# A change to a kernel

A Trainium2 kernel in Tile. Each change is traced through the code before it is run; then its result is given, and at the end why.

## The inputs

The reference program's inputs, by name, type and shape:

~~~text
L0_attn_x: float32 [8, 256, 128]
L0_attn_W_q: float32 [128, 128]
L0_attn_W_k: float32 [128, 128]
L0_attn_W_v: float32 [128, 128]
L0_ffn_Wr1: float32 [128, 64]
L0_ffn_br1: float32 [64]
L0_ffn_ln_scale: float32 [64]
L0_ffn_ln_bias: float32 [64]
L0_ffn_Wr2: float32 [64, 8]
L0_ffn_br2: float32 [8]
L0_ffn_W1: float32 [8, 128, 1024]
L0_ffn_b1: float32 [8, 1024]
L0_ffn_W2: float32 [8, 512, 128]
L0_ffn_b2: float32 [8, 128]
L1_attn_conv1_w: float32 [512, 1, 5]
L1_attn_conv1_b: float32 [512]
L1_attn_conv2_w: float32 [128, 4, 5]
L1_attn_conv2_b: float32 [128]
L1_attn_ln0_g: float32 [128]
L1_attn_ln0_b: float32 [128]
L1_attn_Wq: float32 [4, 128, 128]
L1_attn_bq: float32 [4, 128]
L1_attn_Wk: float32 [4, 128, 128]
L1_attn_bk: float32 [4, 128]
L1_attn_Wv: float32 [4, 128, 128]
L1_attn_bv: float32 [4, 128]
L1_attn_lnA_g: float32 [4, 128]
L1_attn_lnA_b: float32 [4, 128]
L1_attn_W1: float32 [128, 512]
L1_attn_b1: float32 [512]
L1_attn_W2: float32 [512, 128]
L1_attn_b2: float32 [128]
L1_attn_ln2_g: float32 [128]
L1_attn_ln2_b: float32 [128]
L1_ffn_w1_w: float32 [512, 128]
L1_ffn_w1_s: float32 [512]
L1_ffn_w2_w: float32 [512, 128]
L1_ffn_w2_s: float32 [512]
L1_ffn_h1_w: float32 [512, 512]
L1_ffn_h1_s: float32 [512]
L1_ffn_h2_w: float32 [512, 512]
L1_ffn_h2_s: float32 [512]
L1_ffn_w3_w: float32 [128, 512]
L1_ffn_w3_s: float32 [128]
~~~

## The kernel

This version passes the check below. Parts that the changes do not touch are left out, as marked.

~~~python
from contextlib import ExitStack
import numpy as np
import concourse.bass as bass
import concourse.tile as tile
from concourse import mybir
from concourse._compat import with_exitstack
from concourse.masks import make_identity
F32 = mybir.dt.float32
I32 = mybir.dt.int32
F16 = mybir.dt.float16
AF = mybir.ActivationFunctionType
ALU = mybir.AluOpType
AX = mybir.AxisListType
PSUM = bass.MemoryType.PSUM
P = 128
B, N, D = 8, 256, 128
T = B * N
NB = 4
TB = T // NB
NT = TB // P
BB = TB // N
E, F = 8, 512
FC = F // P
R = 64
L, NH = 4, 16
HD = D // NH
J, KW = 4, 5
PADN = N + KW - 1
CG = 32
NG = D // CG
SHIFT = 0.21
K = 2
NTT = T // P
UNITS = (K * T + E * (P - 1)) // P
SLOTS = UNITS * P
PAIRS, ODD = 16, 7
assert 2 * PAIRS + ODD == UNITS and ODD == E - 1
_singles = [(2 * PAIRS + i, 1) for i in range(ODD)]
_pairs = [(2 * i, 2) for i in range(PAIRS)]
TILES = _singles[:1] + sum((_pairs[3 * i : 3 * i + 3] + _singles[i + 1 : i + 2] for i in range(4)), [])
TILES += _pairs[12:] + _singles[5:]
NX = len(TILES)
AHEAD = 5
WP = {"w1": (0, 2 * F), "w2": (2 * F, 2 * F + FC * D)}
WP["b1"] = (WP["w2"][1], WP["w2"][1] + 2 * FC)
WP["b2"] = (WP["b1"][1], WP["b1"][1] + D)
WPACK = WP["b2"][1]
HALVES = np.concatenate([np.arange(0, D, 2), np.arange(1, D, 2)])
_COLS = [
    ("conv1_b", NG), ("conv2_b", 1),
    ("bq", L), ("bk", L), ("ln0_g", 1), ("ln0_b", 1), ("lnA_g", L), ("lnA_b", L), ("fb1", FC), ("fb2", 1), ("w1_s", FC), ("w2_s", FC), ("h1_s", FC), ("h2_s", FC), ("w3_s", 1),
]
_ROWS = [
    ("bv", L * D), ("ln2_g", D), ("ln2_b", D),
]
_TABS = [
    ("cosT", N), ("sinT", N), ("cos", NT * D), ("ssin", NT * D), ("heads", D), ("head", NH),
]
_MARKS = [
    ("rev", E), ("before", P), ("tile", 2), ("spare", UNITS), ("later", E * NTT), ("later2", 2 * E), ("full", E * T // P),
]
def _offsets(spec):
    at, found = 0, {}
    for name, n in spec:
        found[name] = (at, at + n)
        at += n
    return found, at
COLS, N_COLS = _offsets(_COLS)
ROWS, N_ROWS = _offsets(_ROWS)
TABS, N_TABS = _offsets(_TABS)
MARKS, N_MARKS = _offsets(_MARKS)
def _tables():
    inv = np.float32(1.0) / np.float32(10000.0) ** (np.arange(0, D, 2, dtype=np.float32) / np.float32(D))
    freqs = np.repeat(np.arange(N, dtype=np.float32)[:, None] * inv[None, :], 2, axis=-1).astype(np.float32)
    cos, sin = np.cos(freqs)[:, HALVES], np.sin(freqs)[:, HALVES]
    ssin = sin * np.where(np.arange(D) < D // 2, -1.0, 1.0).astype(np.float32)
    head = (HALVES[:, None] // HD == np.arange(NH)[None, :]).astype(np.float32)
    heads = np.repeat(head, HD, axis=1) / np.float32(N)
    def every(a):
        return np.tile(np.asarray(a, np.float32), (P, 1))
    def by_token(a):
        return np.tile(a.reshape(N // P, P, D).transpose(1, 0, 2).reshape(P, -1), (1, BB))
    parts = {
        "cosT": cos.T, "sinT": ssin.T, "cos": by_token(cos), "ssin": by_token(ssin), "heads": heads,
        "head": head / np.float32(N),
    }
    marks = {
        "rev": every(np.arange(E, 0, -1)),
        "before": np.triu(np.ones((P, P)), 1),
        "tile": np.pad(np.array([(u // 2, UNITS - u - n) for u, n in TILES]), ((0, P - NX), (0, 0))),
        "spare": K * T + np.arange(SLOTS).reshape(-1, P).T,
        "later": every(np.tile(np.arange(NTT) > 0, E)), "later2": every(np.tile(np.arange(E) > 0, 2)),
        "full": every(np.concatenate([np.tile(np.arange(h, T // P, 2) * P / N, E) for h in (1, 0)])),
    }
    tabs = np.concatenate([parts[n] for n, _ in _TABS], axis=1).astype(np.float32)
    marks = np.concatenate([marks[n] for n, _ in _MARKS], axis=1).astype(np.float32)
    token = [s * (np.arange(NTT)[None, :] * P + np.arange(P)[:, None] + 1) for s in (1, -1)]
    counts = np.concatenate([every(np.repeat(np.arange(P), K * NTT))] + token, axis=1).astype(np.float16)
    return {"tabs": tabs, "marks": marks, "counts": counts}
class Steps:
    HOP = {"PE": 170}
    def __init__(self, rings, look=0):
        self.rings = rings
        self.look = look
        self.steps, self.writers, self.users, self.tiles = [], {}, {}, {}
    def add(self, engine, cost, run, reads=(), writes=(), new=None, lag=0, bias=0, behind=()):
        i = len(self.steps)
        needs = {w for name in (*reads, *writes, *behind) for w in self.writers.get(name, ())}
        for name in {*reads, *writes}:
            self.users.setdefault(name, []).append(i)
        for name in writes:
            self.writers.setdefault(name, []).append(i)
        self.steps.append((engine, cost, run, needs, new or {}, lag, bias))
    def order(self):
        n = len(self.steps)
        rank, ahead, end = [0.0] * n, [[] for _ in range(n)], [None] * n
        for i, (_, _, _, needs, _, _, _) in enumerate(self.steps):
            for d in needs:
                ahead[d].append(i)
        for i in range(n - 1, -1, -1):
            engine, cost, _, _, _, lag, bias = self.steps[i]
            rank[i] = cost + lag + max((rank[j] for j in ahead[i]), default=0)
        missing = [len(s[3]) for s in self.steps]
        left = {name: len(u) for name, u in self.users.items()}
        over, free = {}, {}
        held = {ring: [None] * len(tiles) for ring, tiles in self.rings.items()}
        self.place = {}
        def since(name):
            return 0 if name is None else float("inf") if left[name] else over[name]
        ready, found = [i for i in range(n) if not missing[i]], []
        while ready:
            starts = {}
            for i in ready:
# ... lines 134 to 138 left out
                for ring in set(new.values()):
                    t = max(t, sorted(map(since, held[ring]))[list(new.values()).count(ring) - 1])
                if t < float("inf"):
                    starts.setdefault(engine, []).append((t, i))
            if not starts:
                raise AssertionError([(self.steps[i][0], self.steps[i][4], {r: [(n, left[n]) for n in held[r]] for r in self.steps[i][4].values()}) for i in ready])
            first = min(min(s)[0] for s in starts.values())
            t, i = max(
                ((t, i) for s in starts.values() if min(s)[0] == first for t, i in s if t <= first + self.look),
                key=lambda x: rank[x[1]] + self.steps[x[1]][6],
            )
# ... lines 150 to 153 left out
            for name, ring in new.items():
                had = held[ring]
                at = min(range(len(had)), key=lambda k: since(had[k]))
                had[at], self.place[name] = name, at
            for name in [name for name, u in self.users.items() if i in u]:
                left[name] -= 1
                over[name] = max(over.get(name, 0), end[i])
            for j in ahead[i]:
                missing[j] -= 1
                if not missing[j]:
                    ready.append(j)
        assert len(found) == n
        self.ends = end
        return found
    def trace(self):
        for i in self.order():
            _, _, run, _, new, _, _ = self.steps[i]
            for name, ring in new.items():
                self.tiles[name] = self.rings[ring][self.place[name]]
            run()
@with_exitstack
def tile_network(ctx: ExitStack, tc: tile.TileContext, a: dict, out: bass.AP):
    nc = tc.nc
    const = ctx.enter_context(tc.tile_pool(name="const", bufs=1))
    stream = ctx.enter_context(tc.tile_pool(name="stream", bufs=12))
    feat = ctx.enter_context(tc.tile_pool(name="feat", bufs=7))
    hidp = ctx.enter_context(tc.tile_pool(name="hid", bufs=5))
    small = ctx.enter_context(tc.tile_pool(name="small", bufs=6))
    psp = ctx.enter_context(tc.tile_pool(name="ps", bufs=8, space=PSUM))
    first = ctx.enter_context(ExitStack())
    once = first.enter_context(tc.tile_pool(name="once", bufs=1))
    expp = first.enter_context(tc.tile_pool(name="experts", bufs=4))
    dram = ctx.enter_context(tc.tile_pool(name="dram", bufs=1, space=bass.MemoryType.DRAM))
    tmpp = first.enter_context(tc.tile_pool(name="tmp", bufs=10))
    def res():
        return stream.tile([P, NT, D], F32, tag="res", name="res")
    def featT():
        return feat.tile([P, TB], F32, tag="featT", name="featT")
    def hidden():
        return hidp.tile([P, J * BB * PADN], F32, tag="hid", name="hid")
    def tmp():
        return tmpp.tile([P, TB], F32, tag="tmp", name="tmp")
    def ps():
        return psp.tile([P, TB], F32, tag="ps", name="ps")
    def by_tile(ap, n=NT):
        return ap.rearrange("p (i d) -> p i d", i=n)
    def load(shape, src, tag, pool=const):
        t = pool.tile(shape, F32, tag=tag, name=tag)
        nc.sync.dma_start(out=t, in_=src)
        return t
    ident = const.tile([P, P], F32, tag="ident", name="ident")
    make_identity(nc, ident)
    ones = const.tile([P, P], F32, tag="ones", name="ones")
    nc.gpsimd.memset(ones, 1.0 / N)
    shifts = const.tile([P, P], F32, tag="shifts", name="shifts")
    nc.gpsimd.memset(shifts, SHIFT)
    tiny = const.tile([P, 1], F32, tag="tiny", name="tiny")
    nc.gpsimd.memset(tiny, 1e-6)
    minus_half = const.tile([P, NT], F32, tag="minus_half", name="minus_half")
    nc.gpsimd.memset(minus_half, -0.5)
    def soon(shape, src, tag, pool=once):
        t = pool.tile(shape, F32, tag=tag, name=tag)
        nc.scalar.dma_start(out=t, in_=src)
        return t
    wqkv = soon([P, 3 * D], a["wqkv"], "wqkv")
    xTs, xs = [], []
    for blk in range(NB):
        xT = featT()
        nc.sync.dma_start(out=xT, in_=a["xT"][:, blk * TB : (blk + 1) * TB])
        xTs.append(xT)
    wr1 = soon([P, R], a["Wr1"], "wr1")
    biases = soon([P, R + E], a["biases"].partition_broadcast(P), "biases")
    wr2 = soon([2 * R, 2 * E], a["Wr2"], "wr2")
    lnr = soon([2 * R, 2], a["lnr"], "lnr")
    for blk in range(NB):
        x = res()
        nc.sync.dma_start(
            out=x, in_=a["x"][blk * TB : (blk + 1) * TB, :].rearrange("(i p) d -> p i d", p=P)
        )
        xs.append(x)
    marks = load([P, N_MARKS], a["marks"], "marks", once)
    counts = once.tile([P, (P + 1) * K * NTT], F16, tag="counts", name="counts")
    nc.sync.dma_start(out=counts, in_=a["counts"])
    cols = load([P, N_COLS], a["cols"], "cols")
    rows = load([P, N_ROWS], a["rows"].partition_broadcast(P), "rows")
# ... lines 239 to 242 left out
    fw1 = load([P, F], a["fW1"], "fw1")
    fw2 = load([P, FC, D], a["fW2"].rearrange("(c p) d -> p c d", p=P), "fw2")
    g1 = load([P, F], a["w1T"], "g1")
    g2 = load([P, F], a["w2T"], "g2")
    gh1 = load([P, FC, F], a["h1T"].rearrange("(c p) o -> p c o", p=P), "gh1")
    gh2 = load([P, FC, F], a["h2T"].rearrange("(c p) o -> p c o", p=P), "gh2")
    g3 = load([P, FC, D], a["w3T"].rearrange("(c p) o -> p c o", p=P), "g3")
    def col(name, i=0):
        at = COLS[name][0] + i
        return cols[:, at : at + 1]
    def row(name, i=0, n=None):
        at, end = ROWS[name]
        n = n or end - at
        return rows[:, at + i * n : at + (i + 1) * n]
    def tab(name):
        return tabs[:, TABS[name][0] : TABS[name][1]]
    def mark(name):
        return marks[:, MARKS[name][0] : MARKS[name][1]]
    taps1 = load([P, KW, J * CG], a["taps1"].rearrange("p (k m) -> p k m", k=KW), "taps1")
    taps2 = load([P, NG, KW, CG], a["taps2"].rearrange("p (g k c) -> p g k c", g=NG, k=KW), "taps2")
    def root(src, n, op, scalar):
        r = small.tile([P, n], F32, tag="root", name="root", bufs=12)
        nc.gpsimd.tensor_scalar(r, src, scalar, None, op)
        nc.gpsimd.tensor_tensor(r, r, minus_half[:, :n], ALU.pow)
        return r
    def moments(src):
        mv = small.tile([P, NT, 2], F32, tag="mv", name="mv")
        stats = small.tile([P, NT, 6], F32, tag="stats", name="stats")
        for i in range(NT):
            nc.vector.bn_stats(stats[:, i, :], src[:, i, :])
        for i in range(NT):
            nc.vector.bn_aggr(mv[:, i, :], stats[:, i, :])
        return mv
    def dense(w, src, n_in=1):
        p = ps()
        for c in range(n_in):
            nc.tensor.matmul(p, lhsT=w(c), rhs=src(c), start=(c == 0), stop=(c == n_in - 1))
        return p
    x1 = dram.tile([T, D], F32, tag="x1", name="x1")
    logits = once.tile([P, NB * NT, E], F32, tag="logits", name="logits")
    tiles = NT // BB
    wide = [P, NTT, E]
    def every(name):
        return once.tile([P, NTT, E], F32, tag=name, name=name)
    def each(name):
        return once.tile([P, NTT], F32, tag=name, name=name)
    key, rest = every("key"), every("rest")
    tops = once.tile([P, K, NTT, E], F32, tag="tops", name="tops")
    taken = once.tile([P, E, NTT], F32, tag="taken", name="taken")
    best = [each(f"best{k}") for k in range(K)]
    km, den = each("km"), each("den")
    share = [const.tile([P, NTT], F32, tag=f"share{k}", name=f"share{k}") for k in range(K)]
# ... lines 295 to 297 left out
        def spread(v):
            return v[:, at].unsqueeze(2).to_broadcast(wide)
# ... lines 300 to 313 left out
    cw = once.tile([P, R], F32, tag="cw", name="cw")
    nc.vector.scalar_tensor_tensor(cw, pc[:, :R], -float(N) / D, wr1, ALU.mult, ALU.add)
    for rows_of in (cw, biases[:, :R]):
        total = small.tile([P, 1], F32, tag="total", name="total")
# ... lines 318 to 320 left out
    nc.scalar.activation(once.tile([P, 1], F32, tag="warm", name="warm"), ones[:, 0:1], AF.Gelu_apprx_tanh)
    opening = Steps({"ps": [ps() for _ in range(8)]}, 150)
    def first_layer(blk):
        xT, x, w = xTs[blk], xs[blk], {}
        qkv = hidden()[:, : NT * 3 * D].rearrange("p (i s d) -> p i s d", i=NT, s=3)
        sq, sk = (small.tile([P, NT], F32, tag=f"sum{n}", name=f"sum{n}") for n in "qk")
        def do(engine, cost, run, reads="", writes="", later=0, new=""):
            def of(names):
                return [f"{n}.{blk}" for n in names.split()]
            opening.add(
                engine, cost, run, of(reads), of(writes) + of(new), {name: "ps" for name in of(new)}, bias=(0, -2500, -5500, -7500)[blk] - later
            )
        def T(name):
            return opening.tiles[f"{name}.{blk}"]
        def junk():
            return once.tile([P, D], F32, tag="junk", name="junk", bufs=4)
        for i in range(NT):
            def project(i=i):
                nc.tensor.matmul(T(f"pq{i}")[:, : 3 * D], lhsT=xT[:, i * P : (i + 1) * P], rhs=wqkv, start=True, stop=True)
            do("PE", 640, project, new=f"pq{i}")
            do("ACT", 480, lambda i=i: nc.scalar.copy(
                qkv[:, i].rearrange("p s d -> p (s d)"), T(f"pq{i}")[:, : 3 * D]), f"pq{i}", f"qkv{i}")
            if (blk, i) in ((2, 0), (2, 1), (2, 2), (2, 3), (3, 0), (3, 1), (3, 2), (3, 3)):
                do("ACT", 480, lambda i=i: nc.scalar.activation(
                    junk(), T(f"pq{i}")[:, D : 2 * D], AF.Square, scale=float(N) ** 0.5, accum_out=sk[:, i : i + 1]
                ), f"pq{i}", f"sk{i}")
            else:
                do("DVE", 370, lambda i=i: nc.vector.tensor_tensor_reduce(
                    junk(), qkv[:, i, 1, :], qkv[:, i, 1, :], float(N), 0.0, ALU.mult, ALU.add, sk[:, i : i + 1]
                ), f"qkv{i}", f"sk{i}")
            do("ACT", 480, lambda i=i: nc.scalar.activation(
                junk(), T(f"pq{i}")[:, :D], AF.Square, scale=float(N) ** 0.5, accum_out=sq[:, i : i + 1]), f"pq{i}", f"sq{i}")
        def keep(name, value):
            w[name] = value
# ... lines 355 to 357 left out
        def keys_values():
            w["kv"] = by_tile(tmp())
            nc.vector.tensor_mul(w["kv"], qkv[:, :, 1, :], qkv[:, :, 2, :])
        do("DVE", 690, keys_values, tiles_of(f"qkv{i}" for i in range(NT)), "kv")
        def sums():
            for b in range(BB):
                for i in range(tiles):
                    n = b * tiles + i
                    nc.tensor.matmul(
                        T("feats")[:, b * D : (b + 1) * D], lhsT=w["rk"][:, n : n + 1].to_broadcast([P, P]), rhs=w["kv"][:, n, :],
                        start=(i == 0), stop=(i == tiles - 1),
                    )
        do("PE", 1050, sums, "rk kv", new="feats")
        def attend():
            w["s"] = by_tile(tmp())
            for b in range(BB):
                at = slice(b * tiles, (b + 1) * tiles)
                nc.vector.tensor_mul(
                    w["s"][:, at, :], qkv[:, at, 0, :], T("feats")[:, b * D : (b + 1) * D].unsqueeze(1).to_broadcast([P, tiles, D])
                )
        do("DVE", 740, attend, "feats", "qf")
        def residual():
            for i in range(NT):
                s = w["s"][:, i, :]
                nc.vector.scalar_tensor_tensor(s, s, w["rq"][:, i : i + 1], x[:, i, :], ALU.mult, ALU.add)
# ... lines 383 to 385 left out
        def turned_s():
            for i in range(NT):
                nc.tensor.transpose(T("p")[:, i * P : (i + 1) * P], w["s"][:, i, :], ident)
        do("PE", 600, turned_s, "s", new="p")
        def copied():
            w["sT"] = featT()
            nc.scalar.copy(w["sT"], T("p"))
        do("ACT", 570, copied, "p", "sT")
        def router():
            for i in range(NT):
                nc.tensor.matmul(T("pr")[:, i * R : (i + 1) * R], lhsT=w["sT"][:, i * P : (i + 1) * P], rhs=cw, start=True, stop=True)
        do("PE", 1000, router, "sT", new="pr")
        def shifted():
            w["shift"] = small.tile([P, NT], F32, tag="shift", name="shift")
            nc.gpsimd.tensor_scalar(w["shift"], w["mv"][:, :, 0], -1.0, None, ALU.mult)
            nc.gpsimd.tensor_tensor(w["shift"], w["shift"], w["rstd"], ALU.mult)
        do("POOL", 440, shifted, "mv rstd", "shift", later=0)
        def normed():
            xs[blk] = res()
            for i in range(NT):
                nc.scalar.activation(
                    xs[blk][:, i, :], w["s"][:, i, :], AF.Identity, bias=w["shift"][:, i : i + 1], scale=w["rstd"][:, i : i + 1]
                )
        do("ACT", 1700, normed, "s shift", "x1", later=0)
        do("SP", 600, lambda: nc.sync.dma_start(
            out=x1[blk * TB : (blk + 1) * TB, :].rearrange("(i p) d -> p i d", p=P), in_=xs[blk]), "x1", "x1out")
        def scaled():
            w["h"] = tmp()[:, : NT * R].rearrange("p (i r) -> p i r", i=NT)
            for i in range(NT):
                nc.vector.scalar_tensor_tensor(
                    w["h"][:, i, :], T("pr")[:, i * R : (i + 1) * R], w["rstd"][:, i : i + 1], biases[:, :R], ALU.mult, ALU.add)
# ... lines 417 to 419 left out
        def scaled2():
            w["hn"] = tmp()[:, : NT * R]
            nc.vector.tensor_mul(
                w["hn"].rearrange("p (i r) -> p i r", i=NT), w["h"], w["rstd2"].unsqueeze(2).to_broadcast([P, NT, R])
            )
        do("DVE", 410, scaled2, "h rstd2", "hn")
        def turned():
            for i in range(NT // 2):
                at = slice(i * P, (i + 1) * P)
                nc.tensor.transpose(T("pT")[:, at], w["hn"][:, at], ident)
        do("PE", 450, turned, "hn", new="pT")
        def gelu():
            w["hT"] = tmp()[:, : NT // 2 * P]
            nc.scalar.activation(w["hT"], T("pT")[:, : NT // 2 * P], AF.Gelu_apprx_tanh, bias=lnr[:, 1:2], scale=lnr[:, 0:1])
        do("ACT", 500, gelu, "pT", "hT")
        def choices():
            for i in range(0, NT, 2):
                nc.tensor.matmul(
                    T("pl")[:, i * E : (i + 2) * E], lhsT=w["hT"][:, i // 2 * P : (i // 2 + 1) * P], rhs=wr2, start=True, stop=True
                )
# ... lines 440 to 445 left out
    for part in range(1):
# ... lines 447 to 450 left out
        )
    with tc.manual_schedule():
        opening.trace()
    def busy(p):
        return nc.tensor.matmul(p, lhsT=ident, rhs=tab("cos"), start=True, stop=True)
    with tc.manual_schedule():
        upto = once.tile([P, E, NTT], F32, tag="upto", name="upto")
# ... lines 458 to 463 left out
        nc.tensor.matmul(pc[:, E : 2 * E], lhsT=mark("before"), rhs=per_lane, start=True, stop=True)
# ... lines 465 to 467 left out
        def few(name, n=E, dt=F32):
            return once.tile([P, n], dt, tag=name, name=name)
        over = once.tile([P, 2, E, T // P // 2], F32, tag="over", name="over")
        nc.vector.tensor_tensor(
            over, mark("full").rearrange("p (h e j) -> p h e j", h=2, e=E),
            pc[:, 0:E].unsqueeze(1).unsqueeze(3).to_broadcast([P, 2, E, T // P // 2]), ALU.is_lt,
        )
        own, ends, begin = (once.tile([P, 2, E], F32, tag=n, name=n) for n in ("own", "ends", "begin"))
        base, past, leap = few("base"), few("past"), few("leap")
        nc.vector.tensor_reduce(own, over, AX.X, ALU.add)
        nc.vector.tensor_sub(own[:, 1], own[:, 1], own[:, 0])
        nc.vector.tensor_tensor_scan(
            ends.rearrange("p h e -> p (h e)"), mark("later2"), own.rearrange("p h e -> p (h e)"), 0.0, ALU.mult, ALU.add
        )
        ended = once.tile([P, 2, E], F32, tag="ended", name="ended")
        for h in range(2):
            nc.gpsimd.tensor_scalar(ended[:, h], ends[:, h], mark("tile")[:, h : h + 1], None, ALU.is_le)
        n = E
        while n > 1:
            n //= 2
            nc.gpsimd.tensor_add(ended[:, :, :n], ended[:, :, :n], ended[:, :, n : 2 * n])
        owners = few("owners", 1, I32)
        nc.gpsimd.tensor_scalar(owners, ended[:, 0, 0:1], ended[:, 1, 0:1], float(E - 1), ALU.min, ALU.min)
        nc.vector.tensor_sub(begin, ends, own)
        nc.vector.tensor_scalar(base, begin[:, 0], 2.0 * P, -1.0, ALU.mult, ALU.add)
        nc.vector.tensor_add(base, base, pc[:, E : 2 * E])
        nc.vector.tensor_add(upto, upto, base.unsqueeze(2).to_broadcast([P, E, NTT]))
        nc.vector.tensor_scalar(past, ends[:, 0], 2.0 * P, None, ALU.mult)
        nc.vector.scalar_tensor_tensor(leap, begin[:, 1], float(P), past, ALU.mult, ALU.add)
        nc.vector.tensor_scalar(leap, leap, -1.0, float((UNITS - 1) * P), ALU.mult, ALU.add)
        nc.vector.tensor_tensor(taken, upto, past.unsqueeze(2).to_broadcast([P, E, NTT]), ALU.is_ge)
        nc.vector.tensor_mul(taken, taken, leap.unsqueeze(2).to_broadcast([P, E, NTT]))
        nc.vector.tensor_add(upto, upto, taken)
        at = once.tile([P, K, NTT, E], F32, tag="at", name="at")
        nc.vector.tensor_mul(at, tops, upto.rearrange("p e i -> p i e").unsqueeze(1).to_broadcast([P, K, NTT, E]))
        slot = once.tile([P, K, NTT], F32, tag="slot", name="slot")
        nc.vector.tensor_reduce(slot, at, AX.X, ALU.add)
        slots = once.tile([P, K, NTT], I32, tag="slots", name="slots")
        nc.vector.tensor_copy(slots, slot)
        KN = K * NTT
        NC = UNITS
        hi, hi16, lo16 = few("hi", KN, I32), few("hi16", KN, F16), few("lo16", KN, F16)
        flat = slots.rearrange("p k i -> p (k i)")
        nc.vector.tensor_single_scalar(hi, flat, P.bit_length() - 1, ALU.logical_shift_right)
        nc.vector.tensor_copy(hi16, hi)
        nc.vector.scalar_tensor_tensor(lo16, hi, -float(P), flat, ALU.mult, ALU.add)
        number = counts[:, : P * KN].rearrange("p (s n) -> p s n", n=KN)
        token = counts[:, P * KN :]
        oh_lo = hidden()[:, : P * KN // 2].bitcast(F16).rearrange("p (s n) -> p s n", n=KN)
        oh_hi = once.tile([P, NC, KN], F16, tag="oh_hi", name="oh_hi")
        pt = ps()
# ... lines 519 to 530 left out
        source = const.tile([P, NC], I32, tag="source", name="source")
        size = few("size", NC)
        nc.vector.tensor_scalar(size, pt[:, :NC], -1.0, -1.0, ALU.mult, ALU.add)
        nc.vector.scalar_tensor_tensor(size, pt[:, :NC], 1.0, size, ALU.subtract, ALU.max)
        nc.vector.tensor_scalar_max(source, size, 0.0)
    with tc.manual_schedule():
        kth, spare = few("kth", NC), few("spare", NC)
        nc.vector.tensor_scalar(kth, pt[:, :NC], 0.0, float(T), ALU.is_lt, ALU.mult)
        nc.vector.scalar_tensor_tensor(spare, pt[:, :NC], 0.0, mark("spare"), ALU.is_equal, ALU.mult)
        nc.vector.tensor_add(kth, kth, spare)
        dest = const.tile([P, NC], I32, tag="dest", name="dest")
# ... lines 542 to 544 left out
        nc.scalar.activation(once.tile([P, 1], F32, tag="warm2", name="warm2"), m2[:, 0:1], AF.Gelu_apprx_tanh)
# ... lines 546 to 548 left out
    ys = dram.tile([K * T + SLOTS, D], F32, tag="ys", name="ys")
    scattered = []
    keep = tc.keep_in_program_order
    weights, rows_in, landed, featured, gate = {}, {}, {}, {}, {}
    last_load = [None]
    def part(t, name, at, n):
        return weights[t][:, WP[name][0] + at : WP[name][0] + at + n]
    def by_unit(ap, n):
        return ap.rearrange("p (j d) -> p j d", j=n)
    def fetch_weights(t):
        done = last_load[0]
        e = nc.sync.value_load(owners[t : t + 1, 0:1], min_val=0, max_val=E - 1)
        if done is not None:
            traced = [i for i in nc.cur_bb.bb.instructions if i.engine == done.engine]
            behind = traced[[i.name for i in traced].index(done.name) + 1]
            tc.add_manual_dep(
                behind, done.name,
                mybir.DependencyInfo(mybir.DependencyClass.NoSync, mybir.DependencyReason.DATA), reason="in order",
            )
        weights[t] = hidden()[:, :WPACK]
        load = nc.sync.dma_start(out=weights[t], in_=a["experts"][bass.ds(e, 1)].rearrange("o p c -> (o p) c"))
        keep(load)
        last_load[0] = load.ins
        if 2 <= t < AHEAD:
            tc.add_manual_dep(
                load.ins, landed[t - 2].ins.name,
                mybir.DependencyInfo(mybir.DependencyClass.Sync, mybir.DependencyReason.DATA), reason="rows first",
            )
    def fetch_rows(t):
        first_unit, n = TILES[t]
        rows_in[t] = expp.tile([P, 2, D], F32, tag="xg", name="xg", bufs=AHEAD)
        for j in range(n):
            u = first_unit + j
            landed[t] = nc.gpsimd.indirect_dma_start(
                out=rows_in[t][:, j, :], out_offset=None, in_=x1,
                in_offset=bass.IndirectOffsetOnAxis(ap=source[:, u : u + 1], axis=0),
            )
    def turn(t):
        xg, n = rows_in.pop(t), TILES[t][1]
        p = ps()
        for j in range(n):
            keep(nc.tensor.transpose(p[:, j * P : (j + 1) * P], xg[:, j, :], ident))
        xT = featured[t] = expp.tile([P, 2 * P], F32, tag="xT", name="xT", bufs=2)
        keep(nc.scalar.copy(xT[:, : n * P], p[:, : n * P]))
    def widen(t):
        m = TILES[t][1] * P
        xT = featured.pop(t)[:, :m]
        g = gate[t] = expp.tile([P, FC, 2 * P], F32, tag="gate", name="gate", bufs=2)
        for c in range(FC):
            p = ps()
            for half in (1, 0):
                keep(nc.tensor.matmul(
                    p[:, half * m : (half + 1) * m], lhsT=part(t, "w1", half * F + c * P, P), rhs=xT,
                    start=True, stop=True,
                ))
            gl = expp.tile([P, 2 * P], F32, tag="gl", name="gl", bufs=4)[:, :m]
            keep(nc.scalar.activation(gl, p[:, m : 2 * m], AF.Gelu_apprx_tanh, bias=part(t, "b1", FC + c, 1)))
            keep(nc.vector.scalar_tensor_tensor(g[:, c, :m], p[:, :m], part(t, "b1", c, 1), gl, ALU.add, ALU.mult))
    def narrow(t):
        g, (first_unit, n) = gate.pop(t), TILES[t]
        p = ps()
        for j in range(n):
            for c in range(FC):
                keep(nc.tensor.matmul(
                    p[:, j * D : (j + 1) * D], lhsT=g[:, c, j * P : (j + 1) * P], rhs=part(t, "w2", c * D, D),
                    start=(c == 0), stop=(c == FC - 1),
                ))
        y = expp.tile([P, 2 * D], F32, tag="y", name="y", bufs=3)
        y = by_unit(y[:, : n * D], n)
        keep(nc.vector.tensor_add(
            y, by_unit(p[:, : n * D], n), part(t, "b2", 0, D).unsqueeze(1).to_broadcast([P, n, D])
        ))
        for j in range(n):
            u = first_unit + j
            put = nc.gpsimd.indirect_dma_start(
                out=ys, out_offset=bass.IndirectOffsetOnAxis(ap=dest[:, u : u + 1], axis=0),
                in_=y[:, j, :], in_offset=None,
            )
            for other in scattered:
                tc.declare_no_dep(put.ins, other.ins, reason="disjoint rows")
            scattered.append(put)
    for t in range(2):
        fetch_weights(t)
    for t in range(AHEAD):
        fetch_rows(t)
        if t >= 2:
            fetch_weights(t)
    for t in range(NX + 2):
        steps = [(turn, t), (widen, t - 1), (narrow, t - 2)]
        if t < 4:
            steps = [steps[i] for i in ((1, 2, 0) if t < 3 else (2, 1, 0))]
        for step, tile_ in steps:
            if 0 <= tile_ < NX:
                step(tile_)
        if t >= 2:
            if t - 2 + AHEAD < NX:
                fetch_rows(t - 2 + AHEAD)
                fetch_weights(t - 2 + AHEAD)
    first.close()
    tmpp = ctx.enter_context(tc.tile_pool(name="tmp1", bufs=1))
    tiles = NT // BB
    per_batch = [P, BB, N]
    cosT = tab("cosT").unsqueeze(1).to_broadcast(per_batch)
    sinT = tab("sinT").unsqueeze(1).to_broadcast(per_batch)
    HD2 = D // 2
    halves = ((slice(0, HD2), slice(HD2, D)), (slice(HD2, D), slice(0, HD2)))
    def by_batch(ap):
        return ap.rearrange("p (b n) -> p b n", b=BB)
    def chunked(ap):
        return ap[:, : FC * TB].rearrange("p (c t) -> p c t", c=FC)
    half = const.tile([P, FC], F32, tag="half", name="half")
    both = const.tile([P, FC], F32, tag="both", name="both")
    nc.vector.tensor_scalar(half, cols[:, COLS["w1_s"][0] : COLS["w1_s"][1]], 0.5, None, ALU.mult)
    nc.vector.tensor_mul(both, half, cols[:, COLS["w2_s"][0] : COLS["w2_s"][1]])
    def stock(n, shape, tag, pool=tmpp):
        return [pool.tile(shape, F32, tag=f"{tag}{i}", name=f"{tag}{i}", bufs=1) for i in range(n)]
    plan = Steps(look=0, rings={
        "ps": [psp.tile([P, TB], F32, tag="ps", name="ps") for _ in range(8)], "tmp": stock(21, [P, TB], "t"),
        "hid": [hidp.tile([P, J * BB * PADN], F32, tag="hid", name="hid") for _ in range(5)],
        "featT": [feat.tile([P, TB], F32, tag="featT", name="featT") for _ in range(7)],
# ... lines 669 to 673 left out
    def second_layer(blk):
        def of(names):
            return [n if "." in n else f"{n}.{blk}" for n in names.split()]
        def do(engine, cost, run, reads="", writes="", lag=0, behind="", later=0, **new):
            plan.add(
                engine, cost, run, of(reads), of(writes) + of(" ".join(new)),
                {f"{n}.{blk}": ring for n, ring in new.items()}, lag, (0, -10000, -12500, -16500)[blk] - later, of(behind),
            )
        def T(name):
            return v[f"{name}.{blk}"]
        def keep_as(name, value):
            v[f"{name}.{blk}"] = value
        def moments_of(src, mv, n=NT, at=0, cost=1240, more=""):
            def run():
                m = small.tile([P, NT, 2], F32, tag="mv", name="mv")[:, :n]
                stats = small.tile([P, NT, 6], F32, tag="stats", name="stats")
                for i in range(n):
                    nc.vector.bn_stats(stats[:, i, :], by_tile(T(src))[:, at + i, :])
                for i in range(n):
                    nc.vector.bn_aggr(m[:, i, :], stats[:, i, :])
                keep_as(mv, m)
            do("DVE", cost * n // NT, run, f"{src} {more}", mv)
        def root_of(mv, r, eps, n=NT):
            do("POOL", 1350, lambda: keep_as(r, root(T(mv)[:, :, 1], n, ALU.add, eps)), mv, r)
        def shift_of(mv, r, sh):
            def run():
                shift = small.tile([P, NT], F32, tag="shift", name="shift")
                nc.gpsimd.tensor_scalar(shift, T(mv)[:, :, 0], -1.0, None, ALU.mult)
                nc.gpsimd.tensor_tensor(shift, shift, T(r), ALU.mult)
                keep_as(sh, shift)
            do("POOL", 620, run, f"{mv} {r}", sh)
        def centre(dst, src, mv, r, n=NT, at=0, cost=1120, out="", **new):
            def run():
                for i in range(n):
                    nc.vector.tensor_scalar(
                        by_tile(T(dst))[:, at + i, :], by_tile(T(src))[:, at + i, :], T(mv)[:, i, 0:1], T(r)[:, i : i + 1],
                        ALU.subtract, ALU.mult,
                    )
            do("DVE", cost * n // NT, run, f"{src} {mv} {r}" + (f" {dst}" if out else ""), out or ("" if dst in new else dst), **new)
        def scale_shift(dst, src, r, sh):
            def run():
                for i in range(NT):
                    nc.scalar.activation(
                        by_tile(T(dst))[:, i, :], by_tile(T(src))[:, i, :], AF.Identity, bias=T(sh)[:, i : i + 1],
                        scale=T(r)[:, i : i + 1],
                    )
            do("ACT", 1700, run, f"{src} {r} {sh}", dst)
        def turn(dst, src, n=NT, at=0, more="", behind=""):
            def run():
                for i in range(at, at + n):
                    nc.tensor.transpose(T(dst)[:, i * P : (i + 1) * P], T(src)[:, i * P : (i + 1) * P], ident)
            do("PE", 590 * n // NT, run, f"{src} {more}", behind=behind, **{dst: "ps"})
        def product(dst, w, src, step=0, of_=1, new=True, at=slice(0, TB)):
            def run():
                nc.tensor.matmul(T(dst)[:, at], lhsT=w(), rhs=src(), start=(step == 0), stop=(step == of_ - 1))
            return run
# ... lines 730 to 732 left out
        for h in range(parts):
            def fetch(h=h, n=n):
                for k, queue in enumerate((nc.sync, nc.scalar if blk == 0 else nc.sync)):
# ... lines 736 to 741 left out
                    if blk == 1:
                        for name in soonest:
                            tc.add_manual_dep(
# ... lines 745 to 748 left out
        for h in range(parts):
            for i in range(h * n, (h + 1) * n):
                def combine(i=i):
                    at = blk * NT + i
                    s, x = by_tile(T("s"))[:, i, :], xs[blk][:, i, :]
                    nc.vector.scalar_tensor_tensor(s, T("got")[:, i, 0, :], m1[:, at : at + 1], x, ALU.mult, ALU.add)
                    nc.vector.scalar_tensor_tensor(s, T("got")[:, i, 1, :], m2[:, at : at + 1], s, ALU.mult, ALU.add)
                do("DVE", 600, combine, f"got got{h}" + (" s" if i else ""), f"s_{h}",
                   behind="x_0.0" if blk or h else "", **({} if i else {"s": "tmp"}))
            if blk == 0 and h == parts - 1:
                do("ACT", 1500, lambda: nc.scalar.activation(
                    small.tile([P, 1], F32, tag="warm", name="warm"), T("s")[:, 0:1], AF.Gelu), f"s s_{h}", "")
            moments_of("s", f"mvc{h}", n, h * n, more=f"s_{h}")
            root_of(f"mvc{h}", f"rc{h}", 1e-5, n)
            if h == 0:
                def own():
                    keep_as("x", res().rearrange("p i d -> p (i d)"))
                do("DVE", 0, own, "", "x")
                def padded():
                    for t in (T("xp"), T("wide").rearrange("p (g b n) -> p g b n", g=NG, b=BB)):
                        nc.vector.memset(t[..., 0:2], 0.0)
                        nc.vector.memset(t[..., N + 2 : N + 4], 0.0)
                do("DVE", 200, padded, xp="xp", wide="hid")
            centre("x", "s", f"mvc{h}", f"rc{h}", n, h * n, out=f"x_{h}")
            turn(f"px{h}", "x", n, h * n, more=f"x_{h}", behind="pc_1.0" if blk == 1 else "")
            at = slice(h * per, (h + 1) * per)
            do("ACT", 600 if parts == 1 else 380, lambda h=h, at=at: nc.scalar.copy(
                T("xp")[:, at, 2 : N + 2], by_batch(T(f"px{h}"))[:, at, :]), f"px{h} xp", f"xp_{h}")
        for h in range(parts):
            def conv1(h=h):
                at = slice(h * per, (h + 1) * per)
                for k in range(KW):
                    for g in range(NG):
                        on = slice(g * CG, (g + 1) * CG)
                        nc.tensor.matmul(
                            by_batch(T(f"pg{g}"))[:, at, :], lhsT=taps1[on, k, :], rhs=T("xp")[on, at, k : k + N],
                            start=(k == 0), stop=(k == KW - 1), tile_position=(g * CG, 0),
                        )
# ... lines 787 to 791 left out
                def gelu1(g=g, at=at):
                    h1 = T("wide").rearrange("p (g b n) -> p g b n", g=NG, b=BB)
                    nc.scalar.activation(h1[:, g, at, 2 : N + 2], by_batch(T(f"pg{g}"))[:, at, :], AF.Gelu, bias=col("conv1_b", g))
                do("ACT", 640 if parts == 1 else 400, gelu1, f"pg{g} pg_{h} wide", f"hg{g}_{h}")
            def conv2(at=at):
                h1 = T("wide").rearrange("p (g b n) -> p g b n", g=NG, b=BB)
                for k in range(KW):
                    for g in range(NG):
                        nc.tensor.matmul(
                            by_batch(T("pc"))[g * CG : (g + 1) * CG, at, :], lhsT=taps2[:, g, k, :], rhs=h1[:, g, at, k : k + N],
                            start=(k == 0), stop=(k == KW - 1), tile_position=(0, g * CG),
                        )
# ... lines 804 to 814 left out
        def affine(dst, p, g, b):
            do("ACT", 770, lambda: nc.scalar.activation(T(dst), T(p), AF.Identity, bias=b, scale=g), p, **{dst: "featT"})
        affine("h0", "pn0", col("ln0_g"), col("ln0_b"))
        def attention(l, hT, out):
            def t(name):
                return T(f"{name}{l}")
            def do_(engine, cost, run, reads="", writes="", **new):
                def named(names):
                    return " ".join(n if n in (hT, out) else f"{n}{l}" for n in names.split())
                do(engine, cost, run, named(reads), named(writes), **{n if n == out else f"{n}{l}": r for n, r in new.items()})
            do_("PE", 860, lambda: nc.tensor.matmul(t("pk"), lhsT=wk[:, l, :], rhs=T(hT), start=True, stop=True), hT, pk="ps")
            def gelu_k():
                ksum = small.tile([P, BB], F32, tag="ksum", name="ksum")
                keep_as(f"ksum{l}", ksum)
                for b in range(BB):
                    at = slice(b * N, (b + 1) * N)
                    nc.scalar.activation(t("kT")[:, at], t("pk")[:, at], AF.Gelu, bias=col("bk", l), accum_out=ksum[:, b : b + 1])
# ... lines 832 to 834 left out
            def exchange():
                for mine, other in halves:
                    nc.scalar.copy(t("pq")[mine, :], t("q")[other, :])
            do_("ACT", 1340, exchange, "q", "pq")
            def times_v():
                for i in range(NT):
                    nc.tensor.matmul(
                        t("pv")[:, i * D : (i + 1) * D], lhsT=T(hT)[:, i * P : (i + 1) * P], rhs=wv[:, l, :], start=True, stop=True
                    )
# ... lines 844 to 847 left out
            def mean():
                means = small.tile([P, BB, NH], F32, tag="means", name="means")
                keep_as(f"means{l}", means)
                nc.gpsimd.tensor_scalar(t("ksum"), t("ksum"), SHIFT * N, None, ALU.add)
                nc.gpsimd.tensor_tensor(
                    means, t("ksum").unsqueeze(2).to_broadcast([P, BB, NH]),
                    tab("head").unsqueeze(1).to_broadcast([P, BB, NH]), ALU.mult,
                )
            do_("POOL", 560, mean, "ksum", "means")
            def turn_k():
                for i in range(NT):
                    nc.tensor.transpose(t("kp")[:, i * P : (i + 1) * P], t("kT")[:, i * P : (i + 1) * P], ident)
# ... lines 860 to 863 left out
            def sine_k():
                for mine, other in halves:
                    nc.vector.scalar_tensor_tensor(
                        by_tile(t("ks"))[:, :, mine], by_tile(t("kp"))[:, :, other], SHIFT, by_tile(tab("ssin"))[:, :, mine],
                        ALU.add, ALU.mult,
                    )
# ... lines 870 to 876 left out
            def k_v():
                for b in range(BB):
                    for i in range(tiles):
                        at = slice((b * tiles + i) * D, (b * tiles + i + 1) * D)
                        nc.tensor.matmul(
                            t("pkv")[:, b * D : (b + 1) * D], lhsT=t("kr")[:, at], rhs=t("v")[:, at],
                            start=(i == 0), stop=(i == tiles - 1),
                        )
# ... lines 885 to 889 left out
            def denominators():
                means, pd = t("means"), t("pd")
                nc.tensor.matmul(
                    pd[:, : NT * NH], lhsT=shifts, rhs=means.unsqueeze(2).to_broadcast([P, BB, tiles, NH]), start=True, stop=False
                )
                for i in range(NT):
                    nc.tensor.matmul(
                        pd[:, i * NH : (i + 1) * NH], lhsT=t("q")[:, i * P : (i + 1) * P], rhs=means[:, i // tiles, :],
                        start=False, stop=(i == NT - 1),
                    )
            do_("PE", 1250, denominators, "means q", pd="ps")
            def guarded():
                z = small.tile([P, NT * NH], F32, tag="z", name="z")
                keep_as(f"z{l}", z)
                nc.scalar.activation(z, t("pd")[:, : NT * NH], AF.Identity, bias=tiny)
            do_("ACT", 260, guarded, "pd", "z")
            do_("DVE", 380, lambda: nc.vector.reciprocal(t("z"), t("z")), "z", "z")
            def numerators():
                for i in range(NT):
                    nc.tensor.matmul(
                        t("po")[:, i * P : (i + 1) * P], lhsT=t("qr")[:, i * P : (i + 1) * P], rhs=t("kvh")[:, i // tiles, :],
                        start=True, stop=True,
                    )
# ... lines 913 to 917 left out
            def back():
                for i in range(NT):
                    nc.tensor.transpose(t("pr")[:, i * P : (i + 1) * P], T(hT)[:, i * P : (i + 1) * P], ident)
# ... lines 921 to 934 left out
            def gelu_f(c=c):
                nc.scalar.activation(chunked(T("f"))[:, c, :], T(f"pf{c}"), AF.Gelu, bias=col("fb1", c))
# ... lines 937 to 948 left out
        def scaled_g():
            for i in range(NT):
                nc.vector.scalar_tensor_tensor(
                    by_tile(T("nf"))[:, i, :], by_tile(T("psf"))[:, i, :], T("mvf")[:, i, 0:1], row("ln2_g"), ALU.subtract, ALU.mult
                )
        do("DVE", 1400, scaled_g, "psf mvf", nf="tmp")
        def add_xb():
            for i in range(NT):
                n = by_tile(T("nf"))[:, i, :]
                nc.vector.scalar_tensor_tensor(n, n, T("rf")[:, i : i + 1], by_tile(T("xb"))[:, i, :], ALU.mult, ALU.add)
# ... lines 959 to 975 left out
        def chunk(name, c):
            return chunked(T(name))[:, c, :] if name in ("g", "w") else T(f"{name}{c}")
# ... lines 978 to 996 left out
        def own_y():
            keep_as("y", res().rearrange("p i d -> p (i d)"))
# ... lines 999 to 1012 left out
            def store(h=h):
                at = blk * TB + h * n * P
                nc.sync.dma_start(
                    out=out[at : at + n * P, :].rearrange("(i p) d -> p i d", p=P), in_=by_tile(T("y"))[:, h * n : (h + 1) * n, :]
                )
# ... lines 1018 to 1024 left out
def _laid_out(v):
    def by_col(x):
        return x.reshape(-1, P).T
    def by_group(x):
        return np.moveaxis(x, (2, 1), (0, 1)).reshape(P, -1)
# ... lines 1030 to 1039 left out
    experts = np.concatenate(
        [
            v["L0_ffn_W1"],
            v["L0_ffn_W2"].reshape(E, FC, P, D).transpose(0, 2, 1, 3).reshape(E, P, FC * D),
            v["L0_ffn_b1"].reshape(E, 2 * FC, P).transpose(0, 2, 1),
            np.repeat(v["L0_ffn_b2"][:, None, :], P, axis=1),
# ... lines 1046 to 1060 left out
    return {
# ... lines 1062 to 1066 left out
        "lnr": np.tile(np.stack([v["L0_ffn_ln_scale"], v["L0_ffn_ln_bias"]], axis=1), (2, 1)),
# ... lines 1068 to 1075 left out
def kernel(**inputs):
# ... lines 1077 to 1080 left out
    for name, x in _laid_out({n: np.asarray(x) for n, x in inputs.items()}).items():
        x = np.ascontiguousarray(x)
        arrays[f"in_{name}_dram"] = x
        aps[name] = nc.dram_tensor(f"in_{name}_dram", x.shape, mybir.dt.from_np(x.dtype), kind="ExternalInput").ap()
    out = nc.dram_tensor("out_0_dram", (T, D), F32, kind="ExternalOutput").ap()
# ... lines 1086 to 1090 left out
~~~

## The check

Each version is built for the chip and then run in the instruction-level simulator with its race detector on. The run must end, and the outputs must be finite and agree with the reference within bounds. A version can fail by a data race, a semaphore race, a deadlock, NaN or inf, wrong values, a read of memory that it has not written, or a refusal by the build. The simulator fills memory that was never written with NaN and refuses most reads of bytes that still belong to an earlier tile. Tile gives a tile its slot at its first write; tiles of one tag take their slots in the order in which the code first writes them, while other ready work may be reordered; a deadlock over slots is found when the kernel is built. The race detector takes semaphore waits and drains, with what follows from them, as order. Queue order serves between TensorE's matmuls and transposes, except in the row-tile case below; on another engine it does not order a compute instruction's write after an earlier compute instruction's read, whatever the distance. It also counts as data races, when nothing orders them, two engines on one PSUM bank and 32-partition quadrant, reads included; two matmuls from different row tiles of one tiling mode into one bank and quadrant; and two Pool instructions in which different Q7 cores both read or both write the same 16 partitions, the cores being counted from each operand's start partition. A wait on an engine's compute instruction covers its earlier compute instructions. Most reads of SBUF or PSUM bytes last written under another tensor's name are refused, padding included.

## Change 1, to the kernel above

~~~diff
--- before.py
+++ after.py
@@ -37,9 +37,10 @@
 assert 2 * PAIRS + ODD == UNITS and ODD == E - 1
 _singles = [(2 * PAIRS + i, 1) for i in range(ODD)]
 _pairs = [(2 * i, 2) for i in range(PAIRS)]
-TILES = _singles[:1] + sum((_pairs[3 * i : 3 * i + 3] + _singles[i + 1 : i + 2] for i in range(4)), [])
-TILES += _pairs[12:] + _singles[5:]
-NX = len(TILES)
+TILES = _singles[2:3] + sum((_pairs[4 * i : 4 * i + 4] + _singles[i + 3 : i + 4] for i in range(2)), [])
+TILES += _pairs[8:] + _singles[5:]
+TILES += _singles[:2]
+NX = len(TILES) - 2
 AHEAD = 5
 WP = {"w1": (0, 2 * F), "w2": (2 * F, 2 * F + FC * D)}
 WP["b1"] = (WP["w2"][1], WP["w2"][1] + 2 * FC)
@@ -87,7 +88,7 @@
     marks = {
         "rev": every(np.arange(E, 0, -1)),
         "before": np.triu(np.ones((P, P)), 1),
-        "tile": np.pad(np.array([(u // 2, UNITS - u - n) for u, n in TILES]), ((0, P - NX), (0, 0))),
+        "tile": np.pad(np.array([(u // 2, UNITS - u - n) for u, n in TILES]), ((0, P - len(TILES)), (0, 0))),
         "spare": K * T + np.arange(SLOTS).reshape(-1, P).T,
         "later": every(np.tile(np.arange(NTT) > 0, E)), "later2": every(np.tile(np.arange(E) > 0, 2)),
         "full": every(np.concatenate([np.tile(np.arange(h, T // P, 2) * P / N, E) for h in (1, 0)])),
@@ -486,6 +487,8 @@
         while n > 1:
             n //= 2
             nc.gpsimd.tensor_add(ended[:, :, :n], ended[:, :, :n], ended[:, :, n : 2 * n])
+        used = few("used", 1, I32)
+        nc.gpsimd.tensor_scalar(used, ended[:, 0, 0:1], ended[:, 1, 0:1], float(E), ALU.min, ALU.is_lt)
         owners = few("owners", 1, I32)
         nc.gpsimd.tensor_scalar(owners, ended[:, 0, 0:1], ended[:, 1, 0:1], float(E - 1), ALU.min, ALU.min)
         nc.vector.tensor_sub(begin, ends, own)
@@ -575,25 +578,27 @@
                 mybir.DependencyInfo(mybir.DependencyClass.Sync, mybir.DependencyReason.DATA), reason="rows first",
             )
     def fetch_rows(t):
+        rows_in[t] = expp.tile([P, 2, D], F32, tag="xg", name="xg", bufs=AHEAD)
+        gather(t, rows_in[t])
+    def gather(t, xg):
         first_unit, n = TILES[t]
-        rows_in[t] = expp.tile([P, 2, D], F32, tag="xg", name="xg", bufs=AHEAD)
         for j in range(n):
             u = first_unit + j
             landed[t] = nc.gpsimd.indirect_dma_start(
-                out=rows_in[t][:, j, :], out_offset=None, in_=x1,
+                out=xg[:, j, :], out_offset=None, in_=x1,
                 in_offset=bass.IndirectOffsetOnAxis(ap=source[:, u : u + 1], axis=0),
             )
-    def turn(t):
+    def turn(t, xT=None):
         xg, n = rows_in.pop(t), TILES[t][1]
         p = ps()
         for j in range(n):
             keep(nc.tensor.transpose(p[:, j * P : (j + 1) * P], xg[:, j, :], ident))
-        xT = featured[t] = expp.tile([P, 2 * P], F32, tag="xT", name="xT", bufs=2)
+        xT = featured[t] = xT or expp.tile([P, 2 * P], F32, tag="xT", name="xT", bufs=2)
         keep(nc.scalar.copy(xT[:, : n * P], p[:, : n * P]))
-    def widen(t):
+    def widen(t, g=None):
         m = TILES[t][1] * P
         xT = featured.pop(t)[:, :m]
-        g = gate[t] = expp.tile([P, FC, 2 * P], F32, tag="gate", name="gate", bufs=2)
+        g = gate[t] = g or expp.tile([P, FC, 2 * P], F32, tag="gate", name="gate", bufs=2)
         for c in range(FC):
             p = ps()
             for half in (1, 0):
@@ -604,7 +609,7 @@
             gl = expp.tile([P, 2 * P], F32, tag="gl", name="gl", bufs=4)[:, :m]
             keep(nc.scalar.activation(gl, p[:, m : 2 * m], AF.Gelu_apprx_tanh, bias=part(t, "b1", FC + c, 1)))
             keep(nc.vector.scalar_tensor_tensor(g[:, c, :m], p[:, :m], part(t, "b1", c, 1), gl, ALU.add, ALU.mult))
-    def narrow(t):
+    def narrow(t, y=None):
         g, (first_unit, n) = gate.pop(t), TILES[t]
         p = ps()
         for j in range(n):
@@ -613,7 +618,7 @@
                     p[:, j * D : (j + 1) * D], lhsT=g[:, c, j * P : (j + 1) * P], rhs=part(t, "w2", c * D, D),
                     start=(c == 0), stop=(c == FC - 1),
                 ))
-        y = expp.tile([P, 2 * D], F32, tag="y", name="y", bufs=3)
+        y = y or expp.tile([P, 2 * D], F32, tag="y", name="y", bufs=3)
         y = by_unit(y[:, : n * D], n)
         keep(nc.vector.tensor_add(
             y, by_unit(p[:, : n * D], n), part(t, "b2", 0, D).unsqueeze(1).to_broadcast([P, n, D])
@@ -627,13 +632,30 @@
             for other in scattered:
                 tc.declare_no_dep(put.ins, other.ins, reason="disjoint rows")
             scattered.append(put)
+    def seldom():
+        w = weights[NX] = weights[NX + 1] = hidden()[:, :WPACK]
+        xg = rows_in[NX] = rows_in[NX + 1] = expp.tile([P, 2, D], F32, tag="xg", name="xg", bufs=AHEAD)
+        xT = expp.tile([P, 2 * P], F32, tag="xT", name="xT", bufs=2)
+        g = gate[NX] = gate[NX + 1] = expp.tile([P, FC, 2 * P], F32, tag="gate", name="gate", bufs=2)
+        y = expp.tile([P, 2 * D], F32, tag="y", name="y", bufs=3)
+        for t in (NX, NX + 1):
+            e = nc.sync.value_load(owners[t : t + 1, 0:1], min_val=0, max_val=E - 1)
+            nc.sync.dma_start(out=w, in_=a["experts"][bass.ds(e, 1)].rearrange("o p c -> (o p) c"))
+            gather(t, xg)
+            turn(t, xT)
+            widen(t, g)
+            narrow(t, y)
     for t in range(2):
         fetch_weights(t)
     for t in range(AHEAD):
         fetch_rows(t)
         if t >= 2:
             fetch_weights(t)
+    more = nc.values_load(used[NX + 1 : NX + 2, 0:1], min_val=0, max_val=1)
     for t in range(NX + 2):
+        if t == 12:
+            with tc.If(more > 0, preferred_fallthrough_block=False):
+                seldom()
         steps = [(turn, t), (widen, t - 1), (narrow, t - 2)]
         if t < 4:
             steps = [steps[i] for i in ((1, 2, 0) if t < 3 else (2, 1, 0))]
~~~

### Trace

1. Hunks in order.
- TILES: same 16 pairs and 7 singles, reordered; singles 0 and 1 (units 32, 33) move to the end; `NX = len(TILES) - 2`.
- `"tile"` mark: padded by `P - len(TILES)`.
- New `used` [P,1] I32 in `once`, written on GpSimd from `ended`.
- `fetch_rows` split: `gather(t, xg)` takes its destination.
- `turn`, `widen`, `narrow` accept a ready tile through `xT or`, `g or`, `y or`.
- `seldom()`: one tile each of tags hid, xg, xT, gate, y, used for t = NX and NX+1.
- `more` loaded from `used[NX+1]`; at t == 12 a `tc.If(more > 0)` block holds `seldom()`.

2. Counts. UNITS = (4096 + 8·127)//128 = 39. TILES: single 2; pairs 0-3, single 3; pairs 4-7, single 4; pairs 8-15; singles 5, 6; singles 0, 1. That is 1+5+5+8+2+2 = 23 entries, every unit once. NX = 21. TILES[21] = (32,1), TILES[22] = (33,1). The mark has 23 rows padded by 105 to 128. Rows 21 and 22 are (16, 39-32-1 = 6) and (16, 5).

3. Is `used[22]` the right condition? `own[:,1]` is each expert's leftover single count (0 or 1) and `ends[:,1]` its running sum. `ended[:,1,0]` on partition t counts experts with `ends <= mark`. With S singles in use, single index 5 is live when S ≥ 6 and index 6 when S = 7. `ended[22,1,0] < 8` holds exactly when S > 5. `used = min(ended0, ended1) < 8`; for h = 0 the mark is 16 and `ends[:,0]` never exceeds 16 pairs, so ended0 = 8 and ended1 decides. Can unit 32 be live with unit 33 dead? No, index 6 needs S = 7 > 5. If S = 6, tile 21 runs as a dead unit with `owners` clamped by `float(E - 1)`, and `dest` points it at `spare` rows. The condition covers both tiles.

4. Operands of `used`. In0 `ended[:, 0, 0:1]`, pointer scalar `ended[:, 1, 0:1]`, all SBUF, start partition 0, as GpSimd needs no PSUM here. Its Pool neighbours, the `tensor_add` tree and `owners`, also start at partition 0, so each Q7 core keeps its own 16 partitions. `used` is written whole before `values_load` reads partition 22.

5. What does the If do to ordering? Tile schedules an If block as one unit; instructions outside cannot be interleaved with it. A slot taken inside the block must therefore be free already, or be released by work traced before the block, or by work inside it. A slot whose last reader is traced after the block can serve only if that reader is moved ahead of the whole block.

6. State at the top of t = 12. Iteration 11 ran `turn(11)`, `widen(10)`, `narrow(9)`, then `fetch_rows(14)` and `fetch_weights(14)` (11 - 2 + 5 = 14 < 21).
- xg (`bufs=AHEAD` = 5): rows 12, 13, 14 await `turn`; 2 slots can be had. `seldom` takes one.
- xT (`bufs=2`): featured[11] awaits `widen(11)`; the slot of 10 is released by `widen(10)`. One taken.
- gate (`bufs=2`): gate[10] awaits `narrow(10)`; the slot of 9 is released by `narrow(9)`. One taken.
- y (`bufs=3`): released by the scatters of 7, 8, 9, all traced earlier.
- ps (`bufs=8`): nothing from the loop is held across; each `ps()` in the block is consumed in the block.
These five tags fit.

7. Tag hid. `hidp = tc.tile_pool(name="hid", bufs=5)`, and `fetch_weights` does `weights[t] = hidden()[:, :WPACK]`. The last reader of weights[t] is `narrow(t)` (`part(t, "w2", ...)` on TensorE, `part(t, "b2", 0, D)` on VectorE), run in iteration t + 2. The passing code fetches t + 3 after `narrow(t - 2)`, so t-1 to t+3 are live: five tiles in five slots, matching AHEAD = 5. After iteration 11 the live set is weights 10, 11, 12, 13, 14. All five slots are taken, and `seldom` asks for a sixth: `w = weights[NX] = weights[NX + 1] = hidden()[:, :WPACK]`, first written by `nc.sync.dma_start(out=w, ...)` inside the block.

8. Who can free a slot for `w`? Tiles of one tag are first written in code order, so weights 10 to 14 all hold slots before `w` gets one. The earliest release is weights[10], by `narrow(10)`, traced in iteration 12 after the If. Can `narrow(10)` move ahead of the block? Its first matmul writes `p = ps()`, a tile of tag ps traced after the ps tiles of the block's `turn`, `widen` and `narrow`, so those are first written earlier. Its `y` tile likewise follows the block's `y`, written by the `tensor_add` in `narrow(21, y)`, which reads `part(21, "b2", ...)`, that is `w`. The matmuls in `widen(21, g)` also read `w` and write ps tiles that precede `narrow(10)`'s. Weights 11 to 14 are released later still, by `narrow(11)` to `narrow(14)`, under the same constraint. The cycle: the load of `w` needs a hid slot; the slot needs `narrow(10)`; `narrow(10)` needs its ps and y tiles, which come after those of `widen(21)` and `narrow(21)`; those need `w`. The block's atomicity is not needed for the cycle, and it does not depend on the value of `more`, since slots are given at build.

9. Remaining places. Is `xT or ...` safe on a tile object? Its truth value is decided by library code that is not printed; with `None` the default path runs as before. A failure there would be a build refusal, but nothing printed shows one. In `widen`, `featured.pop(t)` follows `turn(t, xT)`, and `gate[t] = g` precedes `gate.pop(t)`; keys 21 and 22 exist in `rows_in` and `weights`. For singles m = 128: `xg[:, 0, :]`, `xT[:, :128]`, `g[:, c, :128]`, `y[:, :128]` are each written before being read. The reload of `w` for t = 22 follows the reads of t = 21 on one tile, which Tile tracks as write after read. `declare_no_dep` between scatters rests on `dest` rows, unique per unit. If the block is skipped, units 32 and 33 are dead, so no token's `ys` row is missing; the second layer's `fetch` is partly left out. The block's loads bypass `last_load`, so `fetch_weights(15)` looks up the load of 14 in `nc.cur_bb.bb.instructions` after the If; whether that basic block still holds it depends on builder behaviour not printed, and a failed `.index` would stop the trace in Python.

10. Weighing. The slot cycle on tag hid follows from printed lines on every schedule: five slots, five live weight tiles, a sixth first write whose release path runs through its own readers. The truth test and the `.index` lookup across the If could stop tracing sooner, but both rest on unknown builder behaviour and rank below. The condition logic and the operands hold. The forecast is a deadlock over slots, found when the kernel is built.

Verdict before the run: it deadlocks (chance of passing: 7 in 100).

### Result

The version deadlocked.

~~~text
DeadlockException: Deadlock detected!
Tile hid_1516 (needed by I-1515, BassTileConditionalBlock from kernel.py::657) is waiting for a slot of tag 'hid' (without tag= or offset=, a tile's tag is its name) of pool 'hid' (bufs=5); all of that tag's slots are held by hid_1254, hid_1319, hid_1384, hid_1448, hid_1513.
If the tiles on a line above must be live at the same time, raise bufs= for their tag or give some of them another tag.
  line 1108, in kernel: with tile.TileContext(nc) as tc:
~~~

## Trying a fix

Step 8 found this fault: `hid_1516` is `seldom`'s `w`, and the five holders are the weights of tiles 10 to 14. The block needs one released beforehand. After `narrow(10)` and before `fetch_weights(15)` only four are live, so the block belongs there.

~~~diff
--- before.py
+++ after.py
@@ -654,7 +654,4 @@
     more = nc.values_load(used[NX + 1 : NX + 2, 0:1], min_val=0, max_val=1)
     for t in range(NX + 2):
-        if t == 12:
-            with tc.If(more > 0, preferred_fallthrough_block=False):
-                seldom()
         steps = [(turn, t), (widen, t - 1), (narrow, t - 2)]
         if t < 4:
@@ -663,4 +660,7 @@
             if 0 <= tile_ < NX:
                 step(tile_)
+        if t == 12:
+            with tc.If(more > 0, preferred_fallthrough_block=False):
+                seldom()
         if t >= 2:
             if t - 2 + AHEAD < NX:
~~~

Weights 11 to 14 plus `w` make five, and the block releases `w` before weights 15 need a slot. At that point xg holds rows 13 and 14, xT holds tile 12 and gate holds tile 11, so each has room. SBUF use does not change. The open risk is how dependencies, `keep` and the ps and gl tiles behave inside the conditional block, which the first deadlock may have hidden. A pass is somewhat more likely than not. Chance of passing: 62 in 100.

The patched version passed the check.

The run confirms that the build now finds a `hid` slot for `w`, with the ps and gl tiles in the block placed as well. The patch cures the fault and keeps the whole change; the block now comes after the steps of t = 12, with the fetches behind it as before. The run does not show whether `more` was 1, so whether the block ran is open, and the patched version was not run on a chip.

## Why change 1 failed

The rule that decides the case is Tile's: an If block is scheduled as one unit, and tiles of one tag are first written in code order. So every slot that the block takes must be freed by work traced before it or inside it, unless a reader traced after it can be ordered ahead of the whole block; `narrow(10)` cannot, because its ps and y tiles come after the block's. Before the change, `fetch_weights(t - 2 + AHEAD)` came only after `narrow(t - 2)`, so each new weight tile found the slot that `narrow` had just given back, and five live tiles always fitted `bufs=5`.

On a chip. The build stops while the instructions are being ordered, so no program exists and nothing reaches a chip.

The trace in hindsight. Steps 7 and 8 decided it. Step 3 is false where it says that `ends[:,0]` never exceeds 16 pairs and that ended1 alone decides: by the `full` marks an expert gets a pair with as few as 129 tokens, so up to 19 pairs fit in the 39 units, and a 17th pair occupies units 32 and 33. All eight experts can also have a leftover single, so index 6 is live for S ≥ 7, not only for S = 7. The step's conclusion stands, since the `min` in `used` gives 1 in each of these cases. Step 8 placed the wait on the load of `w`; the message places it on the block, as step 5 described. Step 9's two doubts rested on unprinted builder code: `xT or ...` and the `.index` lookup in `fetch_weights(15)` after the If. Both stand in the patched version too and did not stop its build. Step 3 rested partly on left-out lines, the expert counts in `pc` and the writes of `dest`.

To carry over. When a `tc.If` block that allocates tiles is put into a software-pipelined loop, count at that exact point, for every tag the block uses, the tiles first written before the block whose last use is traced inside or after the block. Leave out a tile only if that use, and all that it depends on, can be ordered ahead of the whole block. Where the block has one tile of the tag of its own, as with `hid` here, that count plus that one tile must not exceed `bufs`.
